# Attention-phase and output-projection handshakes reworked: free-slot counters with initial credit, first trips peeled out of loops, reuse waits set per tile

A Trainium2 kernel in raw Bass, reviewed for correctness before it was run.

## The reference

~~~python
import numpy as np
import jax
import jax.numpy as jnp
def _softmax(x, axis=-1):
    return jax.nn.softmax(x, axis=axis)
def _gelu(x):
    return jax.nn.gelu(x, approximate=True)
def _silu(x):
    return jax.nn.silu(x)
def _sigmoid(x):
    return jax.nn.sigmoid(x)
def _layernorm(x, axis=-1, eps=1e-05):
    m = jnp.mean(x, axis=axis, keepdims=True)
    v = jnp.var(x, axis=axis, keepdims=True)
    return (x - m) / jnp.sqrt(v + eps)
def _scatter_add(tgt, idx, src, axis=0):
    return tgt.at[idx].add(src)
def _segment_sum(src, seg, n):
    return jax.ops.segment_sum(src, seg, n)
kernel_name = 'mk_prb_d1_jaxref_r8_58ccf2'
def setup_inputs(seed: int=0):
    np.random.seed(seed)
    _w = jnp.asarray
    def _L0_attn_setup():
        import jax, jax.numpy as jnp
        import numpy as np
        B, S, D = (2, 256, 256)
        N_HEADS, N_KV_HEADS = (16, 4)
        HEAD_DIM = D // N_HEADS
        def _apply_rope(xh, positions):
            Dh = xh.shape[-1]
            half = Dh // 2
            freqs = 1.0 / 10000.0 ** (jnp.arange(half, dtype=jnp.float32) / half)
            angles = positions[:, None].astype(jnp.float32) * freqs[None, :]
            cos, sin = (jnp.cos(angles), jnp.sin(angles))
            xp = xh.reshape(*xh.shape[:-1], half, 2)
            x0, x1 = (xp[..., 0], xp[..., 1])
            r0 = x0 * cos - x1 * sin
            r1 = x0 * sin + x1 * cos
            return jnp.stack([r0, r1], axis=-1).reshape(xh.shape)
        key = jax.random.key(seed)
        ks = jax.random.split(key, 5)
        x = jax.random.normal(ks[0], (B, S, D), dtype=jnp.float32)
        W_q = jax.random.normal(ks[1], (D, D), dtype=jnp.float32) * 0.02
        W_k = jax.random.normal(ks[2], (D, N_KV_HEADS * HEAD_DIM), dtype=jnp.float32) * 0.02
        W_v = jax.random.normal(ks[3], (D, N_KV_HEADS * HEAD_DIM), dtype=jnp.float32) * 0.02
        W_o = jax.random.normal(ks[4], (D, D), dtype=jnp.float32) * 0.02
        return {'x': x, 'W_q': W_q, 'W_k': W_k, 'W_v': W_v, 'W_o': W_o}
    _L0_attn_in = _L0_attn_setup()
    def _L0_ffn_setup():
        import jax, jax.numpy as jnp
        import numpy as np
        NUM_EXPERTS = 8
        TOP_K = 2
        HIDDEN = 256
        INTER = 256
        SWIGLU_LIMIT = 7.0
        BATCH, SEQ = (4, 256)
        key = jax.random.key(seed)
        k0, k1, k2, k3, k4 = jax.random.split(key, 5)
        x = jax.random.normal(k0, (BATCH, SEQ, HIDDEN), jnp.float32)
        Wr = jax.random.normal(k1, (HIDDEN, NUM_EXPERTS), jnp.float32) * 0.02
        Wg = jax.random.normal(k2, (NUM_EXPERTS, HIDDEN, INTER), jnp.float32) * 0.02
        Wu = jax.random.normal(k3, (NUM_EXPERTS, HIDDEN, INTER), jnp.float32) * 0.02
        Wd = jax.random.normal(k4, (NUM_EXPERTS, INTER, HIDDEN), jnp.float32) * 0.02
        return {'hidden_states': x, 'Wr': Wr, 'Wg': Wg, 'Wu': Wu, 'Wd': Wd}
    _L0_ffn_in = _L0_ffn_setup()
    _d = {'L0_attn_x': _L0_attn_in['x'], 'L0_attn_W_q': _L0_attn_in['W_q'], 'L0_attn_W_k': _L0_attn_in['W_k'], 'L0_attn_W_v': _L0_attn_in['W_v'], 'L0_attn_W_o': _L0_attn_in['W_o'], 'L0_ffn_Wr': _L0_ffn_in['Wr'], 'L0_ffn_Wg': _L0_ffn_in['Wg'], 'L0_ffn_Wu': _L0_ffn_in['Wu'], 'L0_ffn_Wd': _L0_ffn_in['Wd']}
    _x0 = _d['L0_attn_x']
    _d['L0_attn_x'] = jax.random.normal(jax.random.fold_in(jax.random.key(seed), 1), (2, 1024, 256), dtype=_x0.dtype)
    del _x0
    return _d
def reference(L0_attn_x, L0_attn_W_q, L0_attn_W_k, L0_attn_W_v, L0_attn_W_o, L0_ffn_Wr, L0_ffn_Wg, L0_ffn_Wu, L0_ffn_Wd):
    def _L0_attn_ref(x, W_q, W_k, W_v, W_o):
        import jax, jax.numpy as jnp
        import numpy as np
        B, S, D = (2, 256, 256)
        N_HEADS, N_KV_HEADS = (16, 4)
        HEAD_DIM = D // N_HEADS
        def _apply_rope(xh, positions):
            Dh = xh.shape[-1]
            half = Dh // 2
            freqs = 1.0 / 10000.0 ** (jnp.arange(half, dtype=jnp.float32) / half)
            angles = positions[:, None].astype(jnp.float32) * freqs[None, :]
            cos, sin = (jnp.cos(angles), jnp.sin(angles))
            xp = xh.reshape(*xh.shape[:-1], half, 2)
            x0, x1 = (xp[..., 0], xp[..., 1])
            r0 = x0 * cos - x1 * sin
            r1 = x0 * sin + x1 * cos
            return jnp.stack([r0, r1], axis=-1).reshape(xh.shape)
        b, s, d = x.shape
        positions = jnp.arange(s)
        rep = N_HEADS // N_KV_HEADS
        Q = (x @ W_q).reshape(b, s, N_HEADS, HEAD_DIM).transpose(0, 2, 1, 3)
        K = (x @ W_k).reshape(b, s, N_KV_HEADS, HEAD_DIM).transpose(0, 2, 1, 3)
        V = (x @ W_v).reshape(b, s, N_KV_HEADS, HEAD_DIM).transpose(0, 2, 1, 3)
        Qr = _apply_rope(Q, positions)
        K_rep = jnp.tile(K, (1, rep, 1, 1))
        V_rep = jnp.tile(V, (1, rep, 1, 1))
        Kr = _apply_rope(K_rep, positions)
        scores = jnp.einsum('bhqd,bhkd->bhqk', Qr, Kr) / HEAD_DIM ** 0.5
        weights = jax.nn.softmax(scores, axis=-1)
        out = jnp.einsum('bhqk,bhkd->bhqd', weights, V_rep)
        out = out.transpose(0, 2, 1, 3).reshape(b, s, d)
        return out @ W_o
    def _L0_ffn_ref(hidden_states, Wr, Wg, Wu, Wd):
        import jax, jax.numpy as jnp
        import numpy as np
        NUM_EXPERTS = 8
        TOP_K = 2
        HIDDEN = 256
        INTER = 256
        SWIGLU_LIMIT = 7.0
        BATCH, SEQ = (4, 256)
        router_logits = jnp.einsum('bsh,he->bse', hidden_states, Wr)
        topk_logits, selected = jax.lax.top_k(router_logits, TOP_K)
        router_probs = jax.nn.softmax(topk_logits, axis=-1)
        out = jnp.zeros_like(hidden_states)
        for e in range(NUM_EXPERTS):
            w_e = jnp.where(selected == e, router_probs, 0.0).sum(axis=-1, keepdims=True)
            g = jnp.einsum('bsh,hi->bsi', hidden_states, Wg[e])
            g = jnp.clip(jax.nn.silu(g), -SWIGLU_LIMIT, SWIGLU_LIMIT)
            u = jnp.einsum('bsh,hi->bsi', hidden_states, Wu[e])
            h = jnp.einsum('bsi,ih->bsh', g * u, Wd[e])
            out = out + h * w_e
        return out
    x = L0_attn_x
    xn = _layernorm(x, axis=-1)
    x = x + _L0_attn_ref(xn, L0_attn_W_q, L0_attn_W_k, L0_attn_W_v, L0_attn_W_o) + _L0_ffn_ref(xn, L0_ffn_Wr, L0_ffn_Wg, L0_ffn_Wu, L0_ffn_Wd)
    return x
_drawn_inputs = setup_inputs
def setup_inputs(seed=0):
    import zlib
    import numpy as np
    out = dict(_drawn_inputs(seed))
    spreads = {}
    factors = {'L0_attn_W_q': 8.0,
     'L0_attn_W_k': 8.0,
     'L0_attn_W_v': 8.0,
     'L0_attn_W_o': 8.0,
     'L0_ffn_Wr': 5.458,
     'L0_ffn_Wg': 4.736,
     'L0_ffn_Wu': 4.683,
     'L0_ffn_Wd': 4.686}
    for name, (base, spread) in spreads.items():
        noise = np.random.default_rng([zlib.crc32(name.encode()), seed]).standard_normal(out[name].shape)
        drawn = base * np.exp(spread * noise) if base else spread * noise
        out[name] = jnp.asarray(drawn.astype(out[name].dtype))
    for name, factor in factors.items():
        out[name] = (out[name] * factor).astype(out[name].dtype)
    return out
~~~

## The kernel before

This version passed the check below.

Parts that the change does not touch are left out, as marked.

~~~python
import math
from contextlib import ExitStack
import numpy as np
import concourse.bass as bass
from concourse import mybir
F32 = mybir.dt.float32
F32R = mybir.dt.float32r
I32 = mybir.dt.int32
U32 = mybir.dt.uint32
ALU = mybir.AluOpType
ACT = mybir.ActivationFunctionType
X_AXIS = mybir.AxisListType.X
P = 128
HD = 16
LN_EPS = 1e-5
CLAMP = 7.0
FAR = 3.0e38
def build(nc, x, w_q, w_k, w_v, w_o, w_r, w_g, w_u, w_d, cos_t, sin_t, out):
    B, S, D = x.shape
    C = D // P
    NH = w_q.shape[1] // HD
    KV = w_k.shape[1] // HD
    R = NH // KV
    E, _, F = w_g.shape
    NT = B * S // P
    ST_T = S // P
    G = B * KV
    HALF = S // 2
    KT = S // P
    QT = HALF // P
    TB = 4
    STACK = 4 * HD
    AUG = STACK + 2
    SLOTS = 2 * NT + E
    NA = R * QT * 2
    assert C == 2 and R == 4 and KT == 8 and QT == 4 and E == 8 and HALF == 512 and F == 256
    assert B == 2 and TB * P == HALF
    xt = x.rearrange("b (t p) d -> p (b t) d", p=P)
    out_t = out.rearrange("b (t p) d -> p (b t) d", p=P)
    q_hl = nc.dram_tensor("q_hl", [B, NH, 2 * HD, S], F32, kind="Internal").ap()
    k_st = nc.dram_tensor("k_st", [B, KV, STACK, S], F32, kind="Internal").ap()
    rows_in = nc.dram_tensor("rows_in", [SLOTS * P, D], F32, kind="Internal").ap()
    rows_out = nc.dram_tensor("rows_out", [SLOTS * P, D], F32, kind="Internal").ap()
    with ExitStack() as ctx:
        def sb(name, shape, dt=F32):
            return ctx.enter_context(nc.sbuf_tensor(name, shape, dt))
        def sem(name):
            return ctx.enter_context(nc.semaphore(name))
        big = sb("big", [P, E * C * 3 * F])
        wgu = big[:, 0:E * C * 2 * F].rearrange("p (e c n) -> p e c n", e=E, c=C)
        wdn = big[:, E * C * 2 * F:].rearrange("p (e c n) -> p e c n", e=E, c=C)
        attn_t = big[:, 0:KV * B * S].rearrange("p (k t) -> p k t", k=KV)
        probs = [big[:, KV * B * S + i * R * HALF:KV * B * S + (i + 1) * R * HALF]
                 .rearrange("p (r q) -> p r q", r=R) for i in range(2)]
        xs = sb("xs", [P, NT, D])
        xn = sb("xn", [P, NT, D])
        xn_st = [sb(f"xn_st{h}", [P, TB, D]) for h in range(2)]
        xn_t = [sb(f"xn_t{h}", [P, C, HALF]) for h in range(2)]
        wqk = sb("wqk", [P, C, (NH + KV) * HD])
        wvr = sb("wvr", [P, C, KV * HD + E])
        wo_s = sb("wo_s", [P, KV, D])
        cos_s = sb("cos_s", [P, S])
        sin_s = sb("sin_s", [P, S])
        rope_a = [sb(f"rope_a{m}", [P, HALF]) for m in range(3)]
        rope_b = [sb(f"rope_b{m}", [P, HALF]) for m in range(3)]
        rope_hi = [sb(f"rope_hi{m}", [P, HALF], F32R) for m in range(3)]
        rope_lo = [sb(f"rope_lo{m}", [P, HALF], F32R) for m in range(3)]
        stats = [sb(f"stats{h}", [P, TB, 6]) for h in range(2)]
        mean_var = [sb(f"mean_var{h}", [P, TB, 2]) for h in range(2)]
# ... lines 70 to 91 left out
        cum = [sb(f"cum{i}", [P, E]) for i in range(2)]
        slot_no = sb("slot_no", [P, SLOTS, E])
        slot_ge = sb("slot_ge", [P, SLOTS, E])
        slot_e = sb("slot_e", [P, SLOTS])
        slot_ei = sb("slot_ei", [P, SLOTS], I32)
        place = sb("place", [P, 2 * NT])
        place_i = sb("place_i", [P, 2 * NT], U32)
# ... lines 99 to 106 left out
        y_s = [in_spare(10 + i, D) for i in range(2)]
        o_q = in_spare(6, HALF)
        o_n = in_spare(7, HALF)
        o_t = [in_spare(h, HALF) for h in range(2)]
        qa = [sb(f"qa{h}", [STACK, R, HALF], F32R) for h in range(2)]
        qb = [sb(f"qb{h}", [AUG, R, HALF], F32R) for h in range(2)]
        ka = [sb(f"ka{p}", [STACK, S], F32R) for p in range(2)]
        kb = [sb(f"kb{p}", [AUG, S], F32R) for p in range(2)]
        v_st = [sb(f"v_st{p}", [P, KT, 32]) for p in range(2)]
        mx = sb("mx", [P, R * QT, 2])
        neg_mx = sb("neg_mx", [P, R * QT])
        m_hi = [sb(f"m_hi{h}", [R * QT, P], F32R) for h in range(2)]
        m_lo = [sb(f"m_lo{h}", [R * QT, P], F32R) for h in range(2)]
        rden = sb("rden", [P, HALF // 32])
        y_got = [rope_a[0][:, k * D:(k + 1) * D] for k in range(2)]
        fin = [rope_a[1][:, k * D:(k + 1) * D] for k in range(2)]
        attn_c = [rope_b[i][:, :].rearrange("p (k n) -> p k n", k=KV) for i in range(2)]
        bank = [ctx.enter_context(nc.psum_tensor(f"bank{i}", [P, 1024], F32)) for i in range(4)]
# ... lines 125 to 136 left out
        mx_ps = [half_bank(4), half_bank(5)]
        o_ps = half_bank(6)
        mt_ps = half_bank(7)
        wo_ps = [half_bank(0), half_bank(1)]
# ... lines 141 to 179 left out
        act_ready = sem("act_ready")
        ht_ready = sem("ht_ready")
        act_t_ready = sem("act_t_ready")
        y_ready = sem("y_ready")
        y_copied = sem("y_copied")
        y_stored = [sem(f"y_stored{i}") for i in range(2)]
        qa_loaded = [sem(f"qa_loaded{h}") for h in range(2)]
        qb_loaded = [sem(f"qb_loaded{h}") for h in range(2)]
        ka_loaded = [sem(f"ka_loaded{p}") for p in range(2)]
        kb_loaded = [sem(f"kb_loaded{p}") for p in range(2)]
        v_staged = sem("v_staged")
        mx_scored = sem("mx_scored")
        mx_taken = sem("mx_taken")
        neg_mx_ready = sem("neg_mx_ready")
        mt_ready = sem("mt_ready")
        m_hi_ready = sem("m_hi_ready")
        m_ready = sem("m_ready")
        st_ready = sem("st_ready")
        exp_done = sem("exp_done")
        products_done = sem("products_done")
        o_taken = sem("o_taken")
        norm = sem("norm")
        attn_ready = sem("attn_ready")
        attn_kept = sem("attn_kept")
        y_gathered = sem("y_gathered")
        mix = sem("mix")
        mixed = sem("mixed")
        attn_copied = sem("attn_copied")
        wo_ready = sem("wo_ready")
        fin_ready = sem("fin_ready")
        stored = [sem(f"stored{i}") for i in range(2)]
        block = ctx.enter_context(nc.Block())
        @block.sync
        def _(sp):
            def load_x(b, h):
                t0 = b * ST_T + h * TB
                sp.dma_start(xs[:, t0:t0 + TB, :], xt[:, t0:t0 + TB, :]).then_inc(x_loaded[h], 16)
            load_x(0, 0)
            load_x(0, 1)
            for b in range(1, B):
                for h in range(2):
                    sp.wait_ge(x_loaded[h], 16 * b)
                    load_x(b, h)
            with sp.Fori(0, E) as e:
                for c in range(C):
                    sp.dma_start(wgu[:, e, c, 0:F], w_g[e, c * P:(c + 1) * P, :]).then_inc(experts_loaded, 16)
                    sp.dma_start(wgu[:, e, c, F:2 * F], w_u[e, c * P:(c + 1) * P, :]).then_inc(experts_loaded, 16)
                    sp.dma_start(wdn[:, e, c, :], w_d[e, c * P:(c + 1) * P, :]).then_inc(experts_loaded, 16)
            for b in range(B):
                for h in range(2):
                    n = 6 * b + 3 * h
                    cols = slice(h * HALF, (h + 1) * HALF)
                    for m in range(2):
                        sp.wait_ge(lo_ready, n + m + 1)
# ... lines 234 to 247 left out
            load_rows(1, 1)
            with sp.Fori(0, SLOTS // 2 - 1) as j:
                for i in range(2):
                    sp.wait_ge(xt_ready, 2 * j + i + 1)
                    load_rows(2 * j + i + 2, i)
                    store_rows(2 * j + i, i)
            for i in range(2):
                store_rows(SLOTS - 2 + i, i)
            def load_q(dst, done, g, h):
                b, kv = g // KV, g % KV
                src = q_hl[b].rearrange("(r k) d q -> k d r q", k=KV)[kv][:, :, h * HALF:(h + 1) * HALF]
                for j in range(2):
                    sp.dma_start(dst[h][2 * HD * j:2 * HD * (j + 1), :, :].bitcast(F32), src).then_inc(done[h], 16)
# ... lines 261 to 263 left out
                for row, part in ((STACK, m_hi), (STACK + 1, m_lo)):
                    sp.dma_start(qb[h][row:row + 1, :, :].rearrange("o r (t c) -> o (r t) c", c=P).bitcast(F32),
                                 part[h][:, :].bitcast(F32)).then_inc(qb_loaded[h], 16)
            for m in range(3):
                sp.wait_ge(qk_stored[m], (32, 32, 64)[m] * 2 * B)
            load_k(ka, ka_loaded, 0, 0)
            for h in range(2):
                load_q(qa, qa_loaded, 0, h)
            load_k(ka, ka_loaded, 1, 1)
            load_k(kb, kb_loaded, 0, 0)
            for h in range(2):
                load_q(qb, qb_loaded, 0, h)
                sp.wait_ge(mx_scored, NA * (h + 1))
                load_q(qa, qa_loaded, 1, h)
                sp.wait_ge(m_ready, h + 1)
                load_m(h)
            def period(g, p, last):
                if not last:
                    sp.wait_ge(mx_scored, 2 * NA * (g + 1))
                    load_k(ka, ka_loaded, g + 2, p)
                sp.wait_ge(st_ready, 2 * KT * 2 * g)
                load_k(kb, kb_loaded, g + 1, 1 - p)
                for h in range(2):
                    u = 2 * g + h
                    if not last:
                        sp.wait_ge(mx_scored, NA * (u + 3))
                        load_q(qa, qa_loaded, g + 2, h)
                    sp.wait_ge(st_ready, 2 * KT * (u + 1))
                    load_q(qb, qb_loaded, g + 1, h)
                    sp.wait_ge(m_ready, u + 3)
                    load_m(h)
            with sp.Fori(0, G // 2 - 1) as j:
                for p in range(2):
                    period(2 * j + p, p, False)
            period(G - 2, 0, True)
            def store(t, i):
                sp.wait_ge(fin_ready, t + 1)
                sp.dma_start(out_t[:, t, :], fin[i][:, :]).then_inc(stored[i], 16)
            with sp.Fori(0, NT // 2) as j:
                for i in range(2):
                    store(2 * j + i, i)
            for i in range(2):
                sp.wait_ge(stored[i], 16 * NT // 2)
        @block.gpsimd
        def _(pool):
            pool.memset(zeros[:, :], 0.0).then_inc(pool_made, 1)
            pool.memset(ident[:, :], 0.0).then_inc(pool_made, 1)
            pool.memset(earlier[:, :], 1.0).then_inc(pool_made, 1)
            pool.memset(ones[:, :], 1.0).then_inc(pool_made, 1)
            pool.wait_ge(pool_made, 4)
            pool.affine_select(out=ident[:, :], in_=ident[:, :], compare_op=ALU.not_equal, fill=1.0,
                               base=0, pattern=[[-1, P]], channel_multiplier=1).then_inc(pool_made, 1)
            pool.affine_select(out=earlier[:, :], in_=earlier[:, :], compare_op=ALU.is_gt, fill=0.0,
                               base=0, pattern=[[1, P]], channel_multiplier=-1).then_inc(pool_made, 1)
            pool.memset(eps[:, :], LN_EPS).then_inc(pool_made, 1)
            pool.iota(expert_no[:, :, :], pattern=[[0, 2 * NT], [1, E]], base=0, channel_multiplier=0,
                      allow_small_or_imprecise_dtypes=True).then_inc(pool_made, 1)
            pool.iota(limit[:, :, :], pattern=[[0, E], [P, NT]], base=0, channel_multiplier=0,
                      allow_small_or_imprecise_dtypes=True).then_inc(pool_made, 1)
            pool.iota(slot_no[:, :, :], pattern=[[1, SLOTS], [0, E]], base=0, channel_multiplier=0,
                      allow_small_or_imprecise_dtypes=True).then_inc(pool_made, 1)
            for p in range(2):
                pool.memset(v_st[p][:, :, HD + 1:], 0.0).then_inc(pool_made, 1)
                pool.memset(v_st[p][:, :, HD:HD + 1], 1.0).then_inc(pool_made, 1)
            pool.memset(wo_s[:, :, :], 0.0).then_inc(pool_made, 1)
            for b in range(B):
                for h in range(2):
                    k = 2 * b + h
                    pool.wait_ge(xn_ready, k + 1)
                    pool.tensor_copy(xn[:, bass.ds(b * ST_T + h * TB, TB), :], xn_st[h][:, :, :]).then_inc(xn_kept, 1)
                    for m in range(3):
                        rows_m = (P, P, KV * HD)[m]
                        pool.wait_ge(swapped, 3 * k + m + 1)
                        pool.tensor_tensor(rope_b[m][0:rows_m, :], rope_b[m][0:rows_m, :],
                                           sin_s[0:rows_m, h * HALF:(h + 1) * HALF], ALU.mult).then_inc(sin_done, 1)
            pool.wait_ge(places_ready, 1)
            pool.wait_ge(xn_kept, 2 * B)
            pool.wait_ge(rows_zeroed, 16)
            for n in range(2 * NT):
                pool.indirect_dma_start(
                    out=rows_in[:, :], out_offset=bass.IndirectOffsetOnAxis(ap=place_i[:, n:n + 1], axis=0),
                    in_=xn[:, n % NT, :], in_offset=None).then_inc(scattered, 16)
            def stage_v(g, p):
                pool.tensor_copy(v_st[p][:, :, 0:HD],
                                 v_all[:, (g // KV) * ST_T:(g // KV + 1) * ST_T, (g % KV) * HD:(g % KV + 1) * HD]).then_inc(v_staged, 1)
# ... lines 349 to 352 left out
            for i in range(2):
                pool.wait_ge(y_stored[i], 16 * SLOTS // 2)
            def mix_tile(t):
                for k in range(2):
                    pool.indirect_dma_start(
                        out=y_got[k][:, :], out_offset=None, in_=rows_out[:, :],
                        in_offset=bass.IndirectOffsetOnAxis(ap=place_i[:, k * NT + t:k * NT + t + 1], axis=0)
                    ).then_inc(y_gathered, 16)
                pool.wait_ge(y_gathered, 32 * (t + 1))
                for k in range(2):
                    pool.tensor_scalar(y_got[k][:, :], y_got[k][:, :], gate[:, k, t:t + 1], None,
                                       ALU.mult).then_inc(mix, 1)
                pool.wait_ge(mix, 4 * t + 2)
                pool.tensor_tensor(y_got[0][:, :], y_got[0][:, :], y_got[1][:, :], ALU.add).then_inc(mix, 1)
                pool.wait_ge(mix, 4 * t + 3)
                pool.tensor_tensor(xs[:, t, :], xs[:, t, :], y_got[0][:, :], ALU.add).then_inc(mix, 1)
                pool.wait_ge(mix, 4 * t + 4)
            for g in range(G):
                for t in range(g * NT // G, (g + 1) * NT // G):
                    mix_tile(t)
                for h in range(2):
                    u = 2 * g + h
                    pool.wait_ge(attn_ready, u + 1)
                    q0 = (g // KV) * S + h * HALF
                    pool.tensor_copy(attn_t[:, g % KV, q0:q0 + HALF], o_t[h]).then_inc(attn_kept, 1)
                if g < G - 2:
                    pool.wait_ge(products_done, 2 * KT * (g + 1))
                    stage_v(g + 2, g % 2)
            pool.engine_nop().then_inc(mixed, 1) if False else None
        @block.scalar
        def _(act):
            for c in range(C):
                rows_c = slice(c * P, (c + 1) * P)
                act.dma_start(wqk[:, c, 0:NH * HD], w_q[rows_c, :]).then_inc(small_loaded, 16)
                act.dma_start(wqk[:, c, NH * HD:], w_k[rows_c, :]).then_inc(small_loaded, 16)
                act.dma_start(wvr[:, c, 0:KV * HD], w_v[rows_c, :]).then_inc(small_loaded, 16)
                act.dma_start(wvr[:, c, KV * HD:], w_r[rows_c, :]).then_inc(small_loaded, 16)
            act.dma_start(cos_s[:, :], cos_t).then_inc(small_loaded, 16)
            act.dma_start(sin_s[:, :], sin_t).then_inc(small_loaded, 16)
            act.wait_ge(pool_made, 15)
            for r in range(R):
                act.dma_start(wo_s[32 * r:32 * r + HD, :, :],
                              w_o.rearrange("(r k d) n -> r d k n", r=R, d=HD)[r]).then_inc(wo_loaded, 16)
            act.dma_start(rows_in.rearrange("(t p) d -> p t d", p=P),
                          zeros[:, :].unsqueeze(1).to_broadcast([P, SLOTS, D])).then_inc(rows_zeroed, 16)
            for b in range(B):
                for h in range(2):
# ... lines 400 to 416 left out
            act.activation(gate_t[:, 1, :], gate_t[:, 0, :], ACT.Exp).then_inc(gate_exp, 1)
            def expert(t, i, first, last):
                if not first:
                    act.wait_ge(ht_ready, t)
                    act.activation(act_t[1 - i][:, :, :].rearrange("p c n -> p (c n)"), ht_ps[1 - i][:, 0:F],
                                   ACT.Copy).then_inc(act_t_ready, 1)
                if not last:
                    act.wait_ge(xt_ready, t + 2)
                    act.activation(rows_t[1 - i][:, :, :].rearrange("p c n -> p (c n)"), xt_ps[1 - i][:, 0:D],
# ... lines 426 to 429 left out
            act.activation(rows_t[0][:, :, :].rearrange("p c n -> p (c n)"), xt_ps[0][:, 0:D],
                           ACT.Copy).then_inc(rows_t_ready, 1)
            expert(0, 0, True, False)
            expert(1, 1, False, False)
            with act.Fori(1, SLOTS // 2 - 1) as j:
                for i in range(2):
                    expert(2 * j + i, i, False, False)
            expert(SLOTS - 2, 0, False, False)
            expert(SLOTS - 1, 1, False, True)
            act.wait_ge(ht_ready, SLOTS)
            act.activation(act_t[1][:, :, :].rearrange("p c n -> p (c n)"), ht_ps[1][:, 0:F],
                           ACT.Copy).then_inc(act_t_ready, 1)
            def exps(u, first=False):
                for kt in range(KT):
                    s = KT * u + kt
                    if not first or kt >= 2:
                        act.wait_ge(products_done, s - 1)
                    for j in range(2):
                        act.wait_ge(st_ready, 2 * s + j + 1)
                        act.activation(probs[kt % 2][:, 2 * j:2 * j + 2, :].rearrange("p r q -> p (r q)"),
                                       st_ps[j][:, :], ACT.Exp, scale=1.0 / math.sqrt(HD)).then_inc(exp_done, 1)
            exps(0, True)
            with act.Fori(1, 2 * G) as u:
                exps(u)
            act.wait_ge(attn_kept, 2 * G)
            with act.Fori(0, NT // 2) as j:
                for i in range(2):
                    t = 2 * j + i
                    act.wait_ge(wo_ready, 2 * j)
                    act.activation(attn_c[i][:, :, :], attn_t[:, :, bass.ts(t, P)], ACT.Copy).then_inc(attn_copied, 1)
        @block.vector
        def _(dve):
            for p in range(2):
                nc.vector.memset(kb[p][STACK:AUG, :].bitcast(F32), 1.0).then_inc(vec_made, 1)
            for b in range(B):
                for h in range(2):
                    k = 2 * b + h
                    t0 = b * ST_T + h * TB
                    N_LN = 3
                    dve.wait_ge(x_loaded[h], 16 * (b + 1))
                    for j in range(TB):
                        last = nc.vector.bn_stats(stats[h][:, j, :], xs[:, t0 + j, :])
                    last.then_inc(dve_ln, 1)
                    dve.wait_ge(dve_ln, N_LN * k + 1)
                    for j in range(TB):
                        last = nc.vector.bn_aggr(mean_var[h][:, j, :], stats[h][:, j, :])
                    last.then_inc(stats_ready, 1)
                    dve.wait_ge(std_ready, k + 1)
                    nc.vector.reciprocal(rstd[h][:, :], std[h][:, :]).then_inc(dve_ln, 1)
                    dve.wait_ge(dve_ln, N_LN * k + 2)
                    dve.wait_ge(stats_ready, k + 1)
                    dve.wait_ge(xn_kept, k - h)
                    dve.wait_ge(tr_ready, C * (k - h))
# ... lines 483 to 497 left out
                    for m in range(3):
                        rows_m = (P, P, KV * HD)[m]
                        dve.wait_ge(swapped, 3 * k + m + 1)
                        nc.vector.tensor_tensor(rope_a[m][0:rows_m, :], rope_a[m][0:rows_m, :],
                                                cos_s[0:rows_m, h * HALF:(h + 1) * HALF], ALU.mult).then_inc(cos_done, 1)
                    for m in range(3):
                        rows_m = (P, P, KV * HD)[m]
# ... lines 505 to 558 left out
            ends = cum[csrc]
            link(nc.vector.tensor_tensor(slot_ge[:, :, :], ends[:, :].unsqueeze(1).to_broadcast([P, SLOTS, E]),
                                         slot_no[:, :, :], ALU.is_le))
            link(nc.vector.reduce_sum(slot_e[:, :], slot_ge[:, :, :], axis=X_AXIS))
# ... lines 563 to 577 left out
            nc.vector.tensor_tensor(gate[:, 1, :], gate_t[:, 1, :], gate[:, 0, :], ALU.mult).then_inc(gates_ready, 1)
            def expert(t, i):
                dve.wait_ge(silu_ready, t + 1)
                nc.vector.tensor_scalar(act_g[i][:, :], act_g[i][:, :], CLAMP, -CLAMP, ALU.min, ALU.max).then_inc(clip_done, 1)
                dve.wait_ge(clip_done, t + 1)
                nc.vector.tensor_tensor(act_h[i][:, :], gu_ps[i][:, F:2 * F], act_g[i][:, :], ALU.mult).then_inc(act_ready, 1)
            def take_y(t, i, reused):
                dve.wait_ge(y_ready, t + 1)
                if reused is not None:
                    dve.wait_ge(y_stored[i], reused)
                nc.vector.tensor_copy(y_s[i][:, :], y_ps[i][:, 0:D]).then_inc(y_copied, 1)
            expert(0, 0)
            expert(1, 1)
            take_y(0, 0, None)
            expert(2, 0)
            take_y(1, 1, None)
            expert(3, 1)
            take_y(2, 0, 16)
            with dve.Fori(2, SLOTS // 2) as j:
                expert(2 * j, 0)
                take_y(2 * j - 1, 1, 16 * (j - 1))
                expert(2 * j + 1, 1)
                take_y(2 * j, 0, 16 * j)
            take_y(SLOTS - 1, 1, 16 * (SLOTS // 2 - 1))
            def maxima(v, h, n0):
                for a in range(NA):
                    dve.wait_ge(mx_scored, n0 + a + 1)
                    nc.vector.reduce_max(mx[:, a // 2, a % 2:a % 2 + 1], mx_ps[a % 2], axis=X_AXIS).then_inc(mx_taken, 1)
                dve.wait_ge(mx_taken, n0 + NA)
                nc.vector.tensor_reduce(neg_mx[:, :], mx[:, :, :], X_AXIS, ALU.max, negate=True).then_inc(neg_mx_ready, 1)
            def split_maxima(v, h, loaded):
                dve.wait_ge(mt_ready, v + 1)
                if loaded is not None:
                    dve.wait_ge(qb_loaded[h], loaded)
                nc.vector.tensor_copy(m_hi[h][:, :], mt_ps[0:R * QT, 0:P]).then_inc(m_hi_ready, 1)
                dve.wait_ge(m_hi_ready, v + 1)
                nc.vector.tensor_tensor(m_lo[h][:, :], mt_ps[0:R * QT, 0:P], m_hi[h][:, :].bitcast(F32),
                                        ALU.subtract).then_inc(m_ready, 1)
            def normalise(u, h):
                dve.wait_ge(products_done, KT * (u + 1))
                nc.vector.transpose(o_q[:, :], o_ps).then_inc(o_taken, 1)
                dve.wait_ge(o_taken, u + 1)
                o_b = o_q[:, :].rearrange("p (n d) -> p n d", d=32)
                n_b = o_n[:, :].rearrange("p (n d) -> p n d", d=32)
                nc.vector.reciprocal(rden[:, :], o_b[:, :, HD]).then_inc(norm, 1)
                dve.wait_ge(norm, 2 * u + 1)
                nc.vector.tensor_tensor(n_b[:, :, :], o_b[:, :, :],
                                        rden[:, :].unsqueeze(2).to_broadcast([P, HALF // 32, 32]), ALU.mult).then_inc(norm, 1)
                dve.wait_ge(norm, 2 * u + 2)
                dve.wait_ge(attn_kept, u - h)
                nc.vector.transpose(o_t[h], o_n[:, :]).then_inc(attn_ready, 1)
            for h in range(2):
                maxima(h, h, NA * h)
                split_maxima(h, h, None)
            with dve.Fori(0, G - 1) as g:
                for h in range(2):
                    u = 2 * g + h
                    maxima(u + 2, h, NA * (u + 2))
                    split_maxima(u + 2, h, 64 * (g + 1))
                    normalise(u, h)
            for h in range(2):
                normalise(2 * G - 2 + h, h)
            dve.wait_ge(mix, 4 * NT)
            with dve.Fori(0, NT // 2) as j:
                for i in range(2):
                    t = 2 * j + i
                    dve.wait_ge(wo_ready, t + 1)
                    dve.wait_ge(stored[i], 16 * j)
                    nc.vector.tensor_tensor(fin[i][:, :], wo_ps[i][:, 0:D], xs[:, t, :], ALU.add).then_inc(fin_ready, 1)
        @block.tensor
        def _(pe):
            mm = nc.tensor.matmul
            pe.wait_ge(pool_made, 15)
            pe.wait_ge(small_loaded, 16 * (4 * C + 2))
            for b in range(B):
                for h in range(2):
                    k = 2 * b + h
                    pe.wait_ge(xn_ready, k + 1)
                    for c in range(C):
                        pe.wait_ge(xn_t_ready, C * k)
                        for j in range(TB):
                            last = nc.tensor.transpose(tr_ps[c][:, j * P:(j + 1) * P],
                                                       xn_st[h][:, j, c * P:(c + 1) * P], ident[:, :])
                        last.then_inc(tr_ready, 1)
                    pe.wait_ge(xn_t_ready, C * (k + 1))
                    pe.wait_ge(vr_taken, 2 * k)
                    NV = KV * HD + E
                    for j in range(TB):
                        for c in range(C):
                            last = mm(vr_ps[:, j * NV:(j + 1) * NV], xn_t[h][:, c, j * P:(j + 1) * P], wvr[:, c, :],
# ... lines 668 to 677 left out
            hot = onehot[:, :, :, :].rearrange("p k t e -> p (k t e)")
            mm(rank_ps[:, 0:2 * NT * E], earlier[:, :], hot, start=True, stop=True)
            mm(total_ps[:, 0:2 * NT * E], ones[:, :], hot, start=True, stop=True).then_inc(counts_ready, 1)
            def to_columns(t, i):
                for c in range(C):
# ... lines 683 to 695 left out
            def down(t, i, reused):
                e = pe.value_load(slot_ei[0:1, bass.ds(t, 1)], min_val=0, max_val=E - 1)
                if reused:
                    pe.wait_ge(y_copied, t - 1)
                pe.wait_ge(act_t_ready, t + 1)
                for c in range(C):
                    last = mm(y_ps[i][:, 0:D], act_t[i][:, c, :], wdn[:, e, c, :], start=(c == 0), stop=(c == C - 1))
                last.then_inc(y_ready, 1)
            def expert(t, i, first, last, old=True):
                gate_up(t, i)
                if not first:
                    act_columns(t - 1, 1 - i)
                if not last:
                    pe.wait_ge(rows_loaded[1 - i], 16 * ((t + 1) // 2 + 1) if isinstance(t, int) else old)
                    to_columns(t + 1, 1 - i)
                if not first:
                    down(t - 1, 1 - i, not isinstance(t, int) or t >= 3)
            pe.wait_ge(places_ready, 1)
            pe.wait_ge(experts_loaded, 16 * 3 * C * E)
            pe.wait_ge(rows_loaded[0], 16)
            to_columns(0, 0)
            expert(0, 0, True, False)
            expert(1, 1, False, False)
            with pe.Fori(1, SLOTS // 2 - 1) as j:
                expert(2 * j, 0, False, False, 16 * (j + 1))
                expert(2 * j + 1, 1, False, False, 16 * (j + 2))
            expert(SLOTS - 2, 0, False, False)
            expert(SLOTS - 1, 1, False, True)
            act_columns(SLOTS - 1, 1)
            down(SLOTS - 1, 1, True)
            def score_max(h, p, a, n0):
                r, qt, kh = a // (2 * QT), a // 2 % QT, a % 2
                pe.wait_ge(mx_taken, n0 + a - 1)
                mm(mx_ps[a % 2], qa[h][:, r, qt * P:(qt + 1) * P], ka[p][:, kh * HALF:(kh + 1) * HALF],
                   start=True, stop=True).then_inc(mx_scored, 1)
            def turn_maxima(v):
                pe.wait_ge(neg_mx_ready, v + 1)
                nc.tensor.transpose(mt_ps[0:R * QT, 0:P], neg_mx[:, :], ident[:, :]).then_inc(mt_ready, 1)
            def scores(h, p, kt, s):
                for j in range(2):
                    if s is not None:
                        pe.wait_ge(exp_done, 2 * (s - 1) + j + 1)
                    for r in (2 * j, 2 * j + 1):
                        last = mm(st_ps[j][:, (r - 2 * j) * HALF:(r - 2 * j + 1) * HALF],
                                  kb[p][:, kt * P:(kt + 1) * P], qb[h][:, r, :], start=True, stop=True)
                    last.then_inc(st_ready, 1)
            def values(p, kt, s, u):
                pe.wait_ge(exp_done, 2 * (s + 1))
                if kt == 0:
                    pe.wait_ge(o_taken, u)
                for r in range(R):
                    last = mm(o_ps[32 * r:32 * (r + 1), :], v_st[p][:, kt, :], probs[kt % 2][:, r, :],
                              start=(kt == 0), stop=(kt == KT - 1))
                last.then_inc(products_done, 1)
            pe.wait_ge(y_copied, SLOTS)
            pe.wait_ge(ka_loaded[0], 16)
            for h in range(2):
                pe.wait_ge(qa_loaded[h], 32)
                for a in range(NA):
                    r, qt, kh = a // (2 * QT), a // 2 % QT, a % 2
                    if NA * h + a >= 2:
                        pe.wait_ge(mx_taken, NA * h + a - 1)
                    mm(mx_ps[a % 2], qa[h][:, r, qt * P:(qt + 1) * P], ka[0][:, kh * HALF:(kh + 1) * HALF],
                       start=True, stop=True).then_inc(mx_scored, 1)
                turn_maxima(h)
            pe.wait_ge(vec_made, 2)
            pe.wait_ge(kb_loaded[0], 16)
            pe.wait_ge(qb_loaded[0], 64)
            scores(0, 0, 0, None)
            def group(g, p, last):
                for h in range(2):
                    u = 2 * g + h
                    n0 = NA * (u + 2)
                    for kt in range(KT):
                        s = KT * u + kt
                        if kt < KT - 1:
                            scores(h, p, kt + 1, s + 1)
                        elif h == 0:
                            pe.wait_ge(qb_loaded[1], 64 * (g + 1))
                            scores(1, p, 0, s + 1)
                        elif not last:
                            pe.wait_ge(kb_loaded[1 - p], 16 * ((g - p) // 2 + p) + 16)
                            pe.wait_ge(qb_loaded[0], 64 * (g + 2))
                            scores(0, 1 - p, 0, s + 1)
                        if h == 0 and kt == 0:
                            pe.wait_ge(v_staged, g + 1)
                        values(p, kt, s, u)
                        if not last:
                            if kt == 0:
                                pe.wait_ge(qa_loaded[h], 32 * (g + 2))
                                if h == 0:
                                    pe.wait_ge(ka_loaded[1 - p], 16 * ((g - p) // 2 + p) + 16)
                            for a in range(NA // KT * kt, NA // KT * (kt + 1)):
                                score_max(h, 1 - p, a, n0)
                    if not last:
                        turn_maxima(u + 2)
            with pe.Fori(0, G // 2 - 1) as j:
                for p in range(2):
                    group(2 * j + p, p, False)
            group(G - 2, 0, False)
            group(G - 1, 1, True)
            pe.wait_ge(wo_loaded, 16 * R)
            with pe.Fori(0, NT // 2) as j:
                for i in range(2):
                    t = 2 * j + i
                    pe.wait_ge(attn_copied, t + 1)
                    pe.wait_ge(fin_ready, 2 * j)
                    for kv in range(KV):
                        last = mm(wo_ps[i][:, 0:D], attn_c[i][:, kv, :], wo_s[:, kv, :], start=(kv == 0), stop=(kv == KV - 1))
                    last.then_inc(wo_ready, 1)
def rope_tables(seq):
    half = HD // 2
    freqs = (np.float32(1.0) / np.power(np.float32(10000.0), np.arange(half, dtype=np.float32) / np.float32(half))).astype(np.float32)
    angles = np.arange(seq, dtype=np.float32)[:, None] * freqs[None, :]
    dims = np.arange(P) % HD
    sign = np.where(dims % 2 == 0, -1.0, 1.0).astype(np.float32)
    cos_t = np.cos(angles)[:, dims // 2].T
    sin_t = np.sin(angles)[:, dims // 2].T * sign[:, None]
    return np.ascontiguousarray(cos_t, np.float32), np.ascontiguousarray(sin_t, np.float32)
NAMES = ["L0_attn_x", "L0_attn_W_q", "L0_attn_W_k", "L0_attn_W_v", "L0_attn_W_o",
         "L0_ffn_Wr", "L0_ffn_Wg", "L0_ffn_Wu", "L0_ffn_Wd"]
def kernel(**inputs):
    import concourse.bacc as bacc
    from concourse.bass_utils import run_bass_kernel_spmd
    nc = bacc.Bacc("TRN2", target_bir_lowering=False, num_devices=1)
    arrays = {f"in_{n}": np.ascontiguousarray(inputs[n]) for n in NAMES}
    seq = arrays["in_L0_attn_x"].shape[1]
    arrays["rope_cos"], arrays["rope_sin"] = rope_tables(seq)
    args = [nc.dram_tensor(n, a.shape, F32, kind="ExternalInput").ap() for n, a in arrays.items()]
    out = nc.dram_tensor("out", arrays["in_L0_attn_x"].shape, F32, kind="ExternalOutput").ap()
    build(nc, *args, out)
# ... lines 827 to 829 left out
~~~

## The change

The change rewrites the handshakes that guard buffer reuse so that the attention and output loops no longer begin with waits for zero. `o_taken` and `attn_kept` become free-slot counters, `o_free` and `o_t_free`, credited at the start with one and two slots. The first trips of the projection, copy and finish loops, and one more pair of experts on the tensor engine, are peeled out. Reuse waits become per tile (`t - 1`), so that the two halves of each double buffer can overlap more closely.

~~~diff
--- before.py
+++ after.py
@@ -196,12 +196,12 @@
         m_ready = sem("m_ready")
         st_ready = sem("st_ready")
         exp_done = sem("exp_done")
         products_done = sem("products_done")
-        o_taken = sem("o_taken")
+        o_free = sem("o_free")
         norm = sem("norm")
         attn_ready = sem("attn_ready")
-        attn_kept = sem("attn_kept")
+        o_t_free = sem("o_t_free")
         y_gathered = sem("y_gathered")
         mix = sem("mix")
         mixed = sem("mixed")
         attn_copied = sem("attn_copied")
@@ -280,9 +280,9 @@
             def period(g, p, last):
                 if not last:
                     sp.wait_ge(mx_scored, 2 * NA * (g + 1))
                     load_k(ka, ka_loaded, g + 2, p)
-                sp.wait_ge(st_ready, 2 * KT * 2 * g)
+                sp.wait_ge(st_ready, 2 * KT * 2 * g + 1)
                 load_k(kb, kb_loaded, g + 1, 1 - p)
                 for h in range(2):
                     u = 2 * g + h
                     if not last:
@@ -324,8 +324,9 @@
                       allow_small_or_imprecise_dtypes=True).then_inc(pool_made, 1)
             for p in range(2):
                 pool.memset(v_st[p][:, :, HD + 1:], 0.0).then_inc(pool_made, 1)
                 pool.memset(v_st[p][:, :, HD:HD + 1], 1.0).then_inc(pool_made, 1)
+            pool.sem_inc(o_t_free, 2)
             pool.memset(wo_s[:, :, :], 0.0).then_inc(pool_made, 1)
             for b in range(B):
                 for h in range(2):
                     k = 2 * b + h
@@ -373,9 +374,9 @@
                 for h in range(2):
                     u = 2 * g + h
                     pool.wait_ge(attn_ready, u + 1)
                     q0 = (g // KV) * S + h * HALF
-                    pool.tensor_copy(attn_t[:, g % KV, q0:q0 + HALF], o_t[h]).then_inc(attn_kept, 1)
+                    pool.tensor_copy(attn_t[:, g % KV, q0:q0 + HALF], o_t[h]).then_inc(o_t_free, 1)
                 if g < G - 2:
                     pool.wait_ge(products_done, 2 * KT * (g + 1))
                     stage_v(g + 2, g % 2)
             pool.engine_nop().then_inc(mixed, 1) if False else None
@@ -450,16 +451,21 @@
                                        st_ps[j][:, :], ACT.Exp, scale=1.0 / math.sqrt(HD)).then_inc(exp_done, 1)
             exps(0, True)
             with act.Fori(1, 2 * G) as u:
                 exps(u)
-            act.wait_ge(attn_kept, 2 * G)
-            with act.Fori(0, NT // 2) as j:
+            act.wait_ge(o_t_free, 2 * G + 2)
+            def copy_attn(j, first=False):
                 for i in range(2):
                     t = 2 * j + i
-                    act.wait_ge(wo_ready, 2 * j)
+                    if not first:
+                        act.wait_ge(wo_ready, t - 1)
                     act.activation(attn_c[i][:, :, :], attn_t[:, :, bass.ts(t, P)], ACT.Copy).then_inc(attn_copied, 1)
+            copy_attn(0, True)
+            with act.Fori(1, NT // 2) as j:
+                copy_attn(j)
         @block.vector
         def _(dve):
+            dve.sem_inc(o_free, 1)
             for p in range(2):
                 nc.vector.memset(kb[p][STACK:AUG, :].bitcast(F32), 1.0).then_inc(vec_made, 1)
             for b in range(B):
                 for h in range(2):
@@ -614,18 +620,18 @@
                 nc.vector.tensor_tensor(m_lo[h][:, :], mt_ps[0:R * QT, 0:P], m_hi[h][:, :].bitcast(F32),
                                         ALU.subtract).then_inc(m_ready, 1)
             def normalise(u, h):
                 dve.wait_ge(products_done, KT * (u + 1))
-                nc.vector.transpose(o_q[:, :], o_ps).then_inc(o_taken, 1)
-                dve.wait_ge(o_taken, u + 1)
+                nc.vector.transpose(o_q[:, :], o_ps).then_inc(o_free, 1)
+                dve.wait_ge(o_free, u + 2)
                 o_b = o_q[:, :].rearrange("p (n d) -> p n d", d=32)
                 n_b = o_n[:, :].rearrange("p (n d) -> p n d", d=32)
                 nc.vector.reciprocal(rden[:, :], o_b[:, :, HD]).then_inc(norm, 1)
                 dve.wait_ge(norm, 2 * u + 1)
                 nc.vector.tensor_tensor(n_b[:, :, :], o_b[:, :, :],
                                         rden[:, :].unsqueeze(2).to_broadcast([P, HALF // 32, 32]), ALU.mult).then_inc(norm, 1)
                 dve.wait_ge(norm, 2 * u + 2)
-                dve.wait_ge(attn_kept, u - h)
+                dve.wait_ge(o_t_free, u + 1)
                 nc.vector.transpose(o_t[h], o_n[:, :]).then_inc(attn_ready, 1)
             for h in range(2):
                 maxima(h, h, NA * h)
                 split_maxima(h, h, None)
@@ -637,14 +643,18 @@
                     normalise(u, h)
             for h in range(2):
                 normalise(2 * G - 2 + h, h)
             dve.wait_ge(mix, 4 * NT)
-            with dve.Fori(0, NT // 2) as j:
+            def finish(j, first=False):
                 for i in range(2):
                     t = 2 * j + i
                     dve.wait_ge(wo_ready, t + 1)
-                    dve.wait_ge(stored[i], 16 * j)
+                    if not first:
+                        dve.wait_ge(stored[i], 16 * j)
                     nc.vector.tensor_tensor(fin[i][:, :], wo_ps[i][:, 0:D], xs[:, t, :], ALU.add).then_inc(fin_ready, 1)
+            finish(0, True)
+            with dve.Fori(1, NT // 2) as j:
+                finish(j)
         @block.tensor
         def _(pe):
             mm = nc.tensor.matmul
             pe.wait_ge(pool_made, 15)
@@ -715,9 +725,11 @@
             pe.wait_ge(rows_loaded[0], 16)
             to_columns(0, 0)
             expert(0, 0, True, False)
             expert(1, 1, False, False)
-            with pe.Fori(1, SLOTS // 2 - 1) as j:
+            expert(2, 0, False, False)
+            expert(3, 1, False, False)
+            with pe.Fori(2, SLOTS // 2 - 1) as j:
                 expert(2 * j, 0, False, False, 16 * (j + 1))
                 expert(2 * j + 1, 1, False, False, 16 * (j + 2))
             expert(SLOTS - 2, 0, False, False)
             expert(SLOTS - 1, 1, False, True)
@@ -741,9 +753,9 @@
                     last.then_inc(st_ready, 1)
             def values(p, kt, s, u):
                 pe.wait_ge(exp_done, 2 * (s + 1))
                 if kt == 0:
-                    pe.wait_ge(o_taken, u)
+                    pe.wait_ge(o_free, u + 1)
                 for r in range(R):
                     last = mm(o_ps[32 * r:32 * (r + 1), :], v_st[p][:, kt, :], probs[kt % 2][:, r, :],
                               start=(kt == 0), stop=(kt == KT - 1))
                 last.then_inc(products_done, 1)
@@ -794,16 +806,20 @@
                     group(2 * j + p, p, False)
             group(G - 2, 0, False)
             group(G - 1, 1, True)
             pe.wait_ge(wo_loaded, 16 * R)
-            with pe.Fori(0, NT // 2) as j:
+            def project(j, first=False):
                 for i in range(2):
                     t = 2 * j + i
                     pe.wait_ge(attn_copied, t + 1)
-                    pe.wait_ge(fin_ready, 2 * j)
+                    if not first:
+                        pe.wait_ge(fin_ready, t - 1)
                     for kv in range(KV):
                         last = mm(wo_ps[i][:, 0:D], attn_c[i][:, kv, :], wo_s[:, kv, :], start=(kv == 0), stop=(kv == KV - 1))
                     last.then_inc(wo_ready, 1)
+            project(0, True)
+            with pe.Fori(1, NT // 2) as j:
+                project(j)
 def rope_tables(seq):
     half = HD // 2
     freqs = (np.float32(1.0) / np.power(np.float32(10000.0), np.arange(half, dtype=np.float32) / np.float32(half))).astype(np.float32)
     angles = np.arange(seq, dtype=np.float32)[:, None] * freqs[None, :]
~~~

## The check

The check is the build for the chip, then a run in the instruction-level simulator with its race detector on. The run must end, and the outputs must be finite and agree with the reference within bounds. The ways it can end:

A. it passes
B. a data race: two accesses to the same memory (SBUF, PSUM or DRAM) that nothing orders, a PSUM bank conflict among them
C. a semaphore race: a wait that different increments can meet, or an increment or clear that is not ordered with a wait and can change what the wait sees
D. deadlock or hang: instructions wait on each other for ever, whether the build finds the cycle, the simulator stops, or the run times out
E. NaN or inf turns up in an output or on the way
F. wrong values: finite, but they differ from the reference by more than the check allows
G. a read of memory that was never written or still holds another tile's data, or an access out of bounds
H. the build refuses the kernel: no space, an operand or instruction that the hardware rules do not allow, or a check of the builder such as low-precision accumulation
I. the chip stops the program with an error

## The review, before the run

Constants: B=2, S=1024, NT=16, SLOTS=40, KV=4, G=8, KT=8, NA=32.

**`o_free` (guards `o_ps` and `o_q`).** Only the vector engine increments it: `dve.sem_inc(o_free, 1)` first in its stream, then one per `transpose(o_q, o_ps)`. The tensor engine waits `u + 1` at kt == 0, which is the credit plus u transposes, the same as the old `o_taken >= u`. For u=0 only the credit can meet it, because the first transpose needs `products_done >= 8`, which follows that wait. The vector engine's own `o_free >= u + 2` is the credit plus u+1 transposes, so the `o_q` read stays behind its write.

**`o_t_free` (guards `o_t`).** Only the pool engine increments it: 2 at the start, then one per copy. Before `transpose(o_t[h], ...)` the wait is `u + 1`, so u-1 copies (0..u-2) are done. The last reader of `o_t[h]` is copy u-2, so this is exact. For h=0 it is one copy looser than the old `u - h`, but that extra copy reads the other buffer. For u=0 and u=1 the credit of 2 suffices. The rewrite of `o_n` in the next unit precedes this wait in both versions and rests on the vector engine's waits for its own later transpose and reciprocal, as before. ScalarE's `2 * G + 2` = 18 equals 2 + 16 copies, so all of `attn_t` is written before `copy_attn`.

**`pool.sem_inc` placement.** It carries no data, so firing before earlier memsets finish is harmless. `pool_made` still reaches 15.

**`kb` reload, `st_ready >= 32*g + 1`.** This is stricter than before, so the risk is a cycle. At g=0 the first increment comes from `scores(0, 0, 0, None)`. That needs `kb_loaded[0] >= 16` and `qb_loaded[0] >= 64` (two q loads and two m loads), all issued before `period(0)`. For g ≥ 1, the first score of group g is issued in group g-1 at h=1, kt=7. It needs `kb` and `qb[0]` for group g, both loaded in `period(g-1)`. When `last` is false, the preceding `mx_scored >= 2*NA*(g+1)` already implies it. For `period(G-2, 0, True)` the inputs come from `period(G-3)`. No cycle.

**`attn_c`.** Tile t overwrites what projection t-2 read. `wo_ready >= t - 1` means tiles 0..t-2 are done. The peeled trip has no earlier projection to protect against.

**`wo_ps`.** `fin_ready >= t - 1` covers finish t-2, the last reader of `wo_ps[i]`. The tensor engine may now write `wo_ps[0]` while the vector engine reads `wo_ps[1]`. The Trainium skill's PSUM page makes simultaneous access a collision within one 2 KiB bank. `half_bank(0)` and `half_bank(1)` are 512 fp32 each, apparently separate banks, and the old code already overlapped them the other way round. Reuse of `st_ps[0]`'s space is still behind `attn_copied`, queued after every exp.

**`fin`.** `stored[i] >= 16 * j` is kept for j ≥ 1. Only one store per semaphore is in flight, because the next finish waits for it. The loops cover t=0..15 once on all three engines, and the store loop is unchanged.

**Peeled experts.** The sequence is 0, 1, 2, 3, then 4..37, 38, 39: 40 in all. For t=2, `rows_loaded[1] >= 16*(3//2+1) = 32`, and the loop gave 16*(1+1) = 32. For t=3, `rows_loaded[0] >= 48`, and the loop gave 48. `down(1, 1, False)` drops a wait for 0. `down(2, 0, True)` waits `y_copied >= 1`, which frees `y_ps[0]`. The hidden `gate_up` already took Python integers for 0, 1, 38 and 39, and `act_columns` for 0, 37, 38 and 39.

**Unchanged.** Operands, shapes, dtypes and arithmetic are the same, so no new numerics or uninitialised reads. Integer t in `bass.ts(t, P)` gives a plain slice.

**Least trusted.** The two `sem_inc` calls, above all the increment of 2. No visible line used that call before, so the builder and the race detector must accept a sequencer increment beside completion increments. Both increment sources sit on one engine, with the `sem_inc` ahead of every completion increment on that semaphore in program order, so each wait has one meaning. The extra `value_load` calls add a little register pressure.

A 86%, B 3%, C 4%, D 3%, E 0.5%, F 1%, G 0.5%, H 1.5%, I 0.5%.

Forecast: A

## The result

The version passed the check.

## Why

The pass fits the counts. Each changed wait still covers the accesses that must finish before the instruction behind it.

**`o_free`.** The credit is 1, and each `transpose(o_q[:, :], o_ps)` adds 1. `pe.wait_ge(o_free, u + 1)` therefore means that u transposes have finished, so unit u-1 has been read out of `o_ps` before unit u starts it again. At u=0 the wait is for 1. Only the credit can supply it, since the first transpose waits for `products_done` to reach 8. `dve.wait_ge(o_free, u + 2)` means u+1 transposes, so `o_q` is written before the reciprocal reads it. Had either wait kept its old number, the credit would have stood in for one transpose. The tensor engine could then have written `o_ps` during a read, or the vector engine could have read `o_q` during its write.

**`o_t_free`.** The credit is 2, and each of the 16 pool copies adds 1. `dve.wait_ge(o_t_free, u + 1)` means copies 0..u-2 are finished, and copy u-2 is the last reader of the `o_t[h]` about to be written. The old `u - h` asked for one copy more at h=0, on the other buffer. The total is 18, which is what `act.wait_ge(o_t_free, 2 * G + 2)` asks. With 16 left there, copies 14 and 15 would not have been ordered before the reads of `attn_t`. With a credit of 1, the total would have been 17 and that wait would never have been met.

**`kb` reload.** There are 32 score increments per group. `st_ready >= 32g` means that the scores of group g-1, the last readers of `kb[1 - p]`, are finished, and the added 1 asks for the first score of group g. That score needs nothing that the sync engine issues after the wait:
- At g=0 its loads, the two q loads and two m loads behind `qb_loaded[0] >= 64` included, come before `period(0)`.
- For g from 1 on, its loads come in `period(g-1)`.

A wait of 32(g+1)+1 would have closed a cycle. In code order, the sync engine waits in `period(g)` before `load_k(kb, kb_loaded, g + 1, 1 - p)`. The tensor engine, in `group(g)` at h=1 and kt=7, waits for `kb_loaded[1 - p]` before the first score of group g+1. The sync engine would then wait for a score, and the tensor engine for a load that stands behind that wait.

**Projection.** `wo_ready >= t - 1` means projections 0..t-2 have read `attn_c`. `fin_ready >= t - 1` means finishes 0..t-2 have read `wo_ps`. With two buffers, t-2 is the previous user. A wait of `t - 2` would have let that user still be in flight. The peeled trip covers t=0 and t=1, which have no previous user within these loops; the old loops' reuse waits there were for 0. The loops then cover 2..15 on all three engines. `wo_ps` also cannot meet a late Exp, because the last `values` waits for `exp_done` 2·128 = 256, which is every Exp.

**Peeled experts.** At t=2 and t=3 the integer formula gives `rows_loaded` 32 and 48, as the loop did. `down(1, …)` loses only a wait for 0, and `down(2, …)` keeps `y_copied >= 1`. Starting the loop at 1 after the peel would have run slots 2 and 3 twice.

**Not settled.** None of these slips was run. The definitions of `half_bank`, `load_k` and `gate_up` are not visible, so the bank separation of `wo_ps[0]` and `wo_ps[1]` rests on their names and on the pass. Whether the change saves time is not run.

## On a chip

The tensor engine may now write `wo_ps[0]` while the vector engine reads `wo_ps[1]`. By the Trainium skill's page on PSUM this is clean on a chip only if the two lie in different 2 KiB banks, and `half_bank` is not visible. No chip run is shown, so neither that nor the speed is established.

## The review in hindsight

The review forecast the pass. The step that decided it was turning each new threshold back into a number of finished accesses: `u + 1` on `o_free` as u transposes, `u + 1` on `o_t_free` as copies 0..u-2, and 18 as 2 + 16. It then looked for a cycle behind the one wait that became stricter, `st_ready >= 32*g + 1`, and traced its inputs to earlier loads.

Two steps were thinner than they read.

- For g ≥ 1 it says that `mx_scored` "already implies it" without giving the order that makes this true. In `group` at h=1 and kt=7, `scores(0, 1 - p, 0, s + 1)` stands before the last `score_max` calls.
- It treats `wo_ps` as lying in "`st_ps[0]`'s space" without a visible definition. Its own order, `attn_copied` queued after every exp, and the final `exp_done` wait in `values` each close that point wherever the banks lie.

Its least trusted place, the two `sem_inc` calls, was a question about the tool that reading could not close. The pass shows that the builder and the race detector accepted them.

## What to carry to other kernels

When a counter gains initial credit, rewrite every wait on it, the producer's own and the final drain included, and turn each threshold back into the number of finished accesses it proves. When a reuse wait becomes per tile, check that it names the previous user of that same buffer, which is t-2 with two buffers. When a wait becomes stricter, list what the awaited event needs and check that none of it is issued after the wait. When trips are peeled, compare the integer thresholds with what the loop gave and check that the trips still cover each tile once.
